# Ordering of the reads of the node-sum PSUM banks in the first edge phase

A Trainium2 kernel in raw Bass, reviewed for correctness before it was run.

## The reference

~~~python
import numpy as np
import jax
import jax.numpy as jnp
def _softmax(x, axis=-1):
    return jax.nn.softmax(x, axis=axis)
def _gelu(x):
    return jax.nn.gelu(x, approximate=True)
def _silu(x):
    return jax.nn.silu(x)
def _sigmoid(x):
    return jax.nn.sigmoid(x)
def _layernorm(x, axis=-1, eps=1e-05):
    m = jnp.mean(x, axis=axis, keepdims=True)
    v = jnp.var(x, axis=axis, keepdims=True)
    return (x - m) / jnp.sqrt(v + eps)
def _scatter_add(tgt, idx, src, axis=0):
    return tgt.at[idx].add(src)
def _segment_sum(src, seg, n):
    return jax.ops.segment_sum(src, seg, n)
kernel_name = 'mk_gnn_preln_d2_gnn_r32_193b51'
def setup_inputs(seed: int=0):
    np.random.seed(seed)
    _w = jnp.asarray
    def _rec_inputs():
        import jax
        import jax.numpy as jnp
        _gk = jax.random.key(seed)
        x = -0.0005121 + 1.001 * jax.random.normal(jax.random.fold_in(_gk, 1), (50000, 64), jnp.float32)
        _s = jax.random.randint(jax.random.fold_in(_gk, 2), (25000,), 0, 50000, jnp.int32)
        _d = jax.random.randint(jax.random.fold_in(_gk, 3), (25000,), 0, 50000, jnp.int32)
        _loop = jnp.arange(50000, dtype=jnp.int32)
        src = jnp.concatenate([_s, _d, _loop])
        dst = jnp.concatenate([_d, _s, _loop])
        _o = jnp.argsort(dst, stable=True)
        src = src[_o]
        dst = dst[_o]
        return (x, src, dst)
    x, src, dst = _rec_inputs()
    def _L0_gnn_setup():
        import jax, jax.numpy as jnp
        import numpy as np
        N_NODES = 50000
        N_EDGES = 25000
        DIM_IN = 64
        DIM_HID = 128
        DIM_OUT = 64
        def _linear_init(key, fan_in, fan_out):
            kw, kb = jax.random.split(key)
            bound = 1.0 / np.sqrt(fan_in)
            W = jax.random.uniform(kw, (fan_in, fan_out), minval=-bound, maxval=bound, dtype=jnp.float32)
            b = jax.random.uniform(kb, (fan_out,), minval=-bound, maxval=bound, dtype=jnp.float32)
            return (W, b)
        key = jax.random.key(seed)
        kx, ke, k0, k1, k2 = jax.random.split(key, 5)
        x = jax.random.normal(kx, (N_NODES, DIM_IN), dtype=jnp.float32)
        edge_idx = jax.random.randint(ke, (2, N_EDGES), 0, N_NODES, dtype=jnp.int64)
        W0, b0 = _linear_init(k0, 2 * DIM_IN, DIM_HID)
        W1, b1 = _linear_init(k1, DIM_HID, DIM_HID)
        W2, b2 = _linear_init(k2, DIM_HID, DIM_OUT)
        return {'x': x, 'edge_idx': edge_idx, 'W0': W0, 'b0': b0, 'W1': W1, 'b1': b1, 'W2': W2, 'b2': b2}
    _L0_gnn_all = _L0_gnn_setup()
    _L0_gnn_in = {k: v for k, v in _L0_gnn_all.items() if k in ('W0', 'b0', 'W1', 'b1', 'W2', 'b2')}
    del _L0_gnn_all
    def _L1_gnn_setup():
        import jax, jax.numpy as jnp
        import numpy as np
        N_NODES = 50000
        N_EDGES = 25000
        D = 64
        EPS_GIN = 0.0
        BN_EPS = 1e-05
        key = jax.random.key(seed)
        ks = jax.random.split(key, 9)
        h = jax.random.normal(ks[0], (N_NODES, D), dtype=jnp.float32)
        src = jax.random.randint(ks[1], (N_EDGES,), 0, N_NODES, dtype=jnp.int64)
        dst = jax.random.randint(ks[2], (N_EDGES,), 0, N_NODES, dtype=jnp.int64)
        s = 1.0 / np.sqrt(D)
        W1 = jax.random.uniform(ks[3], (D, D), jnp.float32, -s, s)
        b1 = jax.random.uniform(ks[4], (D,), jnp.float32, -s, s)
        W2 = jax.random.uniform(ks[5], (D, D), jnp.float32, -s, s)
        b2 = jax.random.uniform(ks[6], (D,), jnp.float32, -s, s)
        gamma = jnp.ones((D,), jnp.float32)
        beta = jnp.zeros((D,), jnp.float32)
        return {'h': h, 'W1': W1, 'b1': b1, 'W2': W2, 'b2': b2, 'gamma': gamma, 'beta': beta, 'src': src, 'dst': dst}
    _L1_gnn_all = _L1_gnn_setup()
    _L1_gnn_in = {k: v for k, v in _L1_gnn_all.items() if k in ('W1', 'b1', 'W2', 'b2', 'gamma', 'beta')}
    del _L1_gnn_all
    return {'x': x, 'src': src, 'dst': dst, 'L0_gnn_W0': _L0_gnn_in['W0'], 'L0_gnn_b0': _L0_gnn_in['b0'], 'L0_gnn_W1': _L0_gnn_in['W1'], 'L0_gnn_b1': _L0_gnn_in['b1'], 'L0_gnn_W2': _L0_gnn_in['W2'], 'L0_gnn_b2': _L0_gnn_in['b2'], 'L1_gnn_W1': _L1_gnn_in['W1'], 'L1_gnn_b1': _L1_gnn_in['b1'], 'L1_gnn_W2': _L1_gnn_in['W2'], 'L1_gnn_b2': _L1_gnn_in['b2'], 'L1_gnn_gamma': _L1_gnn_in['gamma'], 'L1_gnn_beta': _L1_gnn_in['beta']}
def reference(x, src, dst, L0_gnn_W0, L0_gnn_b0, L0_gnn_W1, L0_gnn_b1, L0_gnn_W2, L0_gnn_b2, L1_gnn_W1, L1_gnn_b1, L1_gnn_W2, L1_gnn_b2, L1_gnn_gamma, L1_gnn_beta):
    import jax
    import jax.numpy as jnp
    def _L0_gnn_ref(x, edge_idx, W0, b0, W1, b1, W2, b2):
        import jax, jax.numpy as jnp
        import numpy as np
        N_NODES = 50000
        N_EDGES = 25000
        DIM_IN = 64
        DIM_HID = 128
        DIM_OUT = 64
        def _linear_init(key, fan_in, fan_out):
            kw, kb = jax.random.split(key)
            bound = 1.0 / np.sqrt(fan_in)
            W = jax.random.uniform(kw, (fan_in, fan_out), minval=-bound, maxval=bound, dtype=jnp.float32)
            b = jax.random.uniform(kb, (fan_out,), minval=-bound, maxval=bound, dtype=jnp.float32)
            return (W, b)
        row, col = (edge_idx[0], edge_idx[1])
        h = jnp.concatenate([x[row], x[col]], axis=-1)
        h = jax.nn.softplus(h @ W0 + b0)
        h = jax.nn.softplus(h @ W1 + b1)
        h = h @ W2 + b2
        return jax.ops.segment_sum(h, row, num_segments=x.shape[0])
    def _L1_gnn_ref(h, W1, b1, W2, b2, gamma, beta, src, dst):
        import jax, jax.numpy as jnp
        import numpy as np
        N_NODES = 50000
        N_EDGES = 25000
        D = 64
        EPS_GIN = 0.0
        BN_EPS = 1e-05
        n = h.shape[0]
        neigh = jax.ops.segment_sum(h[src], dst, num_segments=n)
        z = (1.0 + EPS_GIN) * h + neigh
        z = jnp.maximum(z @ W1 + b1, 0.0) @ W2 + b2
        mean = jnp.mean(z, axis=0)
        var = jnp.var(z, axis=0)
        z = (z - mean) * jax.lax.rsqrt(var + BN_EPS) * gamma + beta
        z = jnp.maximum(z, 0.0)
        z = h + z
        return z
    edge_index = jnp.stack([src, dst])
    h = jnp.maximum(_layernorm(x, axis=-1), 0.0)
    x = x + _L0_gnn_ref(h, edge_index, L0_gnn_W0, L0_gnn_b0, L0_gnn_W1, L0_gnn_b1, L0_gnn_W2, L0_gnn_b2)
    h = jnp.maximum(_layernorm(x, axis=-1), 0.0)
    x = x + _L1_gnn_ref(h, L1_gnn_W1, L1_gnn_b1, L1_gnn_W2, L1_gnn_b2, L1_gnn_gamma, L1_gnn_beta, src, dst)
    return x
_drawn_inputs = setup_inputs
def setup_inputs(seed=0):
    import zlib
    import numpy as np
    out = dict(_drawn_inputs(seed))
    spreads = {'L1_gnn_gamma': (1.0, 0.2), 'L1_gnn_beta': (0.0, 0.1)}
    factors = {'L0_gnn_b0': 8.0, 'L1_gnn_b1': 2.816, 'L1_gnn_b2': 8.0}
    for name, (base, spread) in spreads.items():
        noise = np.random.default_rng([zlib.crc32(name.encode()), seed]).standard_normal(out[name].shape)
        drawn = base * np.exp(spread * noise) if base else spread * noise
        out[name] = jnp.asarray(drawn.astype(out[name].dtype))
    for name, factor in factors.items():
        out[name] = (out[name] * factor).astype(out[name].dtype)
    return out
~~~

## The kernel before

This version failed with a data race:

~~~text
PsumBankConflict: PSUM bank conflict (core 0): Activation READ(node_sums0) and the earlier DVE READ(node_sums0) both use PSUM bank 4, partitions 0-31, and nothing orders them: the earlier instruction is DVE instruction #434 and engine Activation is only synchronized with DVE instructions through #433. Two engines may not access one 2048-byte PSUM bank within the same 32-partition quadrant at the same time, reads included and whether or not their bytes overlap (here partitions 0-127 on DVE and 0-127 on Activation): the bank is one single-ported RAM per partition and the hardware does not arbitrate. On trn2 the NEFF runs to completion and NRT reports TRAINIUM_NC_ERROR_TYPE_PSUM_COLLISION (NRT_EXEC_COMPLETED_WITH_ERR, code 1004), a colliding read can return corrupted data and a colliding Activation or DVE write is mostly dropped; measured for every pairing of a PE write, an Activation read or write and a DVE read or write in one block, clean across quadrants and across banks. Order the two with a semaphore wait, or put them on different banks. (neuron-cc's scheduler fences such pairs, in a pass concourse does not run; Tile serializes the accesses to each PSUM bank.)
Prior Instruction I-2246 : DVE TensorTensor wait:S[fast0_x_loaded_0]>=16 out=[dt.float32@fast0_total_0_set:[[512, 128], [1, 512]]] in=[dt.float32@node_sums0_set:[[1024, 128], [512, 2], [80, 4], [1, 64]], dt.float32@fast0_x_rows_0_set:[[512, 128], [1, 512]]] op=AluOpType.add  update:S[fast0_total_ready]++1
[cut]
~~~

Parts that the change does not touch are left out, as marked.

~~~python
import concourse.bass as bass
import concourse.mybir as mybir
from contextlib import ExitStack
F32 = mybir.dt.float32
F16 = mybir.dt.float16
I32 = mybir.dt.int32
BF16 = mybir.dt.bfloat16
ALU = mybir.AluOpType
ACT = mybir.ActivationFunctionType
AX = mybir.AxisListType
EXP_LN_SET = "natural_log_exp_and_others"
LN_EPS = 1e-5
BN_EPS = 1e-5
SOFTPLUS_CLAMP = 40.0
EXP_CLAMP = 2.3538526683702e17
RING = 4
def rounds(engine, stages, total, ring=RING):
    last = total + max(lag for lag, _ in stages)
    def step(u, turn, static):
        for lag, body in stages:
            v = u - lag
            slot, t = v % ring, turn + v // ring
# ... lines 23 to 47 left out
def gnn_program(nc, x, src, dst, w0, b0, w1, b1, w2, b2, g_w1, g_b1, g_w2, g_b2, gamma, beta, out):
    N, D = x.shape
    E = src.shape[0]
    HID = w0.shape[1]
    P = 128
    SUBS = 8
    NB = P * SUBS
    BLOCKS = -(-N // NB)
    LAST = BLOCKS - 1
    TAIL = N - LAST * NB
    ROWS = BLOCKS * NB
    BW = SUBS * D
    HALF = SUBS // 2
    TW = HALF * P
    CT = 9
    GT = 3
    GK = CT // GT
    FW = GT * P
    TILES_ALL = BLOCKS * CT
    RAW = -(-(NB + CT * P) // P)
    SURVEY_P = 125
    COLS = E // SURVEY_P
    FIELDS = 5
    PAD = -(-RAW * P // (SURVEY_P * 2)) * SURVEY_P * 2
    SLOTS = 16
    MW = D + SLOTS
    assert HID == 2 * D == 128 and E == COLS * SURVEY_P and TAIL % SUBS == 0 and HALF * P < TAIL
    assert (TAIL - HALF * P) % HALF == 0 and TILES_ALL < 2048 and N < 2048 * 2048
    h0_t = nc.dram_tensor("h0_table", [ROWS, D], F32).ap()
    h1_t = nc.dram_tensor("h1_neighbours_table", [ROWS, MW], F32).ap()
    r_t = nc.dram_tensor("x1_plus_h1", [ROWS, D], F32).ap()
    edge_fields = nc.dram_tensor("edge_fields", [E + PAD, FIELDS], F16).ap()
    with ExitStack() as ctx:
        def sb(name, shape, dt=F32):
            return ctx.enter_context(nc.sbuf_tensor(name, shape, dt))
        def sem(name):
            return ctx.enter_context(nc.semaphore(name))
        def phase_semaphores(phase, prefix):
# ... lines 86 to 90 left out
            def take(name):
                taken.append(nc.alloc_semaphore(f"{prefix}_{name}"))
# ... lines 93 to 134 left out
        banks = [ctx.enter_context(nc.psum_tensor(f"bank{i}", [128, 512], F32)) for i in range(4)]
        node_sums = [ctx.enter_context(nc.psum_tensor(f"node_sums{i}", [128, 1024], F32)) for i in range(2)]
# ... lines 137 to 141 left out
        with ExitStack() as ph, nc.Block("setup") as block:
            w0_parts = [ph.enter_context(nc.sbuf_tensor(f"w0_part{k}", [128, HID], F32)) for k in range(2)]
            b2_parts = [ph.enter_context(nc.sbuf_tensor(f"b2_part{k}", [128, D], BF16)) for k in range(3)]
            b2_left = [ph.enter_context(nc.sbuf_tensor(f"b2_left{k}", [128, D], F32)) for k in range(2)]
# ... lines 146 to 170 left out
            def _(dve):
                V = nc.vector
# ... lines 173 to 227 left out
        def survey():
            P_ = SURVEY_P
            with ExitStack() as ph:
                def whole(n, dt=F32):
                    return ph.enter_context(nc.sbuf_tensor(f"survey_{n}", [P_, COLS], dt))
                def small(n, w=1, p=P_):
                    return ph.enter_context(nc.sbuf_tensor(f"survey_{n}", [p, w], F32))
# ... lines 235 to 240 left out
                fields = ph.enter_context(nc.sbuf_tensor("survey_fields", [P_, COLS, FIELDS], F16))
                pad = ph.enter_context(nc.sbuf_tensor("survey_pad", [P_, PAD // P_ * FIELDS], F16))
                later = small("later", 128, 128)
                end_of_all = ph.enter_context(nc.sbuf_tensor("survey_end_of_all", [1, 1], I32))
# ... lines 245 to 253 left out
                UPTO, SEAM, FAULTS, PLACED = "upto", "seam", "faults", "placed"
                at_step = {}
                with nc.Block("survey") as block:
                    @block.vector
                    def _(dve):
# ... lines 259 to 265 left out
                        V = nc.vector
# ... lines 267 to 373 left out
        def prepare():
            K = 3
            with ExitStack() as ph:
                def t(n, shape, k=RING, dt=F32):
                    return [ph.enter_context(nc.sbuf_tensor(f"prep_{n}_{i}", shape, dt)) for i in range(k)]
# ... lines 379 to 396 left out
                with nc.Block("prepare") as block:
# ... lines 398 to 416 left out
                    def _(pool):
                        G = nc.gpsimd
# ... lines 419 to 439 left out
                    def _(dve):
                        V = nc.vector
# ... lines 442 to 500 left out
                    def _(act):
                        A = nc.scalar.activation
# ... lines 503 to 526 left out
        UNITS = (("own", 0), ("own", 1), ("far", 0), ("far", 1), ("far", 2))
        NU = len(UNITS)
        windows = [(max(0, c - 1), min(SUBS - 1, c + 1) + 1) for c in range(CT)]
        def edges0():
            LAG = 2
            with ExitStack() as ph:
                def t(n, shape, k, dt=F32):
                    return [ph.enter_context(nc.sbuf_tensor(f"fast0_{n}_{i}", shape, dt)) for i in range(k)]
                s = phase_semaphores(ph, "fast0")
                gather_i = t("gather_i", [128, 2 * CT], 2, I32)
                gathered = t("gathered", [128, GT * 2 * D], 2 * GK)
                hot = t("hot", [128, GT * FW], 2 * GK)
                own_rows, x_rows = (t(n, [128, BW], 2) for n in ("own_rows", "x_rows"))
                in_t, e1, h1, e2, h2 = (t(n, [128, 512], 2) for n in ("in_t", "e1", "h1", "e2", "h2"))
# ... lines 541 to 544 left out
                rows_loaded, x_loaded, h1_stored, x1_stored = (
                    [s(f"{n}_{i}") for i in range(2)] for n in ("rows_loaded", "x_loaded", "h1_stored", "x1_stored"))
                gather_done = [s(f"gather_done_{i}") for i in range(2 * GK)]
                (idx_ready, turned, in_ready, pre1_done, e1_ready, m1_ready, l1_ready, h1_ready, pre2_done, e2_ready,
                 m2_ready, l2_ready, h2_ready, raw_done, message_ready, marks_ready, hot_ready, merged) = (
                     s(n) for n in ("idx_ready", "turned", "in_ready", "pre1_done", "e1_ready", "m1_ready", "l1_ready",
                                    "h1_ready", "pre2_done", "e2_ready", "m2_ready", "l2_ready", "h2_ready", "raw_done",
                                    "message_ready", "marks_ready", "hot_ready", "merged"))
                (total_ready, neighbours_ready, sum_done, mean_done, centred_done, squared_done, var_done, log_done,
                 rstd_done, normed_done, x1_ready) = (s(n) for n in (
                     "total_ready", "neighbours_ready", "sum_done", "mean_done", "centred_done", "squared_done",
                     "var_done", "log_done", "rstd_done", "normed_done", "x1_ready"))
                ps_in, ps_1, ps_2, ps_raw = banks[0:4]
# ... lines 558 to 574 left out
                with nc.Block("edges0") as block:
                    @block.sync
                    def _(sp):
# ... lines 578 to 581 left out
                        def load_x(b, q, turn):
                            wait_from(sp, total_ready, b - 1, passed_sp)
                            if is_last(b):
                                full, left = TAIL // P, TAIL % P
# ... lines 586 to 607 left out
                    def _(pool):
                        def gather(k):
                            def body(b, q, turn):
                                slot = q * GK + k
                                if k == 0:
                                    hold(pool, idx_ready, b + 1, passed_pool)
# ... lines 614 to 622 left out
                            return body
                        rounds(pool, [(0, gather(k)) for k in range(GK)], BLOCKS, 2)
                    @block.vector
                    def _(dve):
                        V = nc.vector
                        def indices(b, q, turn):
                            for k in range(GK):
                                wait_from(dve, gather_done[q * GK + k], 96 * turn)
                            V.tensor_copy(gather_i[q][:, :], far_idx[:, bass.ds(b * CT * 2, CT * 2)])\
                             .then_inc(idx_ready, 1)
# ... lines 633 to 646 left out
                        def one_hot(k):
                            def body(b, q, turn):
                                wait_from(dve, merged, GK * (b - 2) + k + 1)
                                for j in range(GT):
                                    lo, hi = windows[k * GT + j]
                                    last = V.tensor_scalar(
                                        hot[q * GK + k][:, j * FW:j * FW + (hi - lo) * P], iota_row[:, lo * P:hi * P],
                                        far_local[:, bass.ds(b * CT + k * GT + j, 1)], None, ALU.is_equal)
                                last.then_inc(hot_ready, 1)
                            return body
                        def marks(b, q, turn):
                            wait_from(dve, merged, GK * (b - 1))
                            V.tensor_tensor(groups(message[q][:, :], MW)[:, :, D:MW],
                                            slot_hot[:, :].unsqueeze(1).to_broadcast([128, CT, SLOTS]),
                                            src_mark[:, bass.ds(b * CT, CT)].unsqueeze(2).to_broadcast([128, CT, SLOTS]),
                                            ALU.mult).then_inc(marks_ready, 1)
                        def add_sums(b, q, turn):
                            dve.wait_ge(merged, GK * (b + 1))
                            dve.wait_ge(x_loaded[q], 16 * (turn + 1) + (16 if is_last(b) else 0))
                            wait_from(dve, x1_ready, b - 1)
                            V.tensor_tensor(total[q][:, :].rearrange("p (h s f) -> p h s f", h=2, f=D),
                                            sums_of(q, slice(0, D)),
                                            x_rows[q][:, :].rearrange("p (h s f) -> p h s f", h=2, f=D),
                                            ALU.add).then_inc(total_ready, 1)
                        def sum_columns(b, q, turn):
                            dve.wait_ge(total_ready, b + 1)
                            V.tensor_reduce(mean[q][:, :], groups(total[q][:, :], D), AX.X, ALU.add).then_inc(sum_done, 1)
                        def mean_of_sum(b, q, turn):
# ... lines 675 to 700 left out
                        for i in range(NU):
                            p = (i - 1) % NU
                            own_lag, p_lag = LAG, LAG - (i - 1) // NU
                            stages += [(own_lag, clamp(i, e1, e1_ready, m1_ready)),
                                       (p_lag, clamp(p, e2, e2_ready, m2_ready))]
                            stages += [(LAG if i < GK else lag, body) for lag, body in before[i]]
                            stages += [(own_lag, softplus(i, ps_1, b0_s, e1, l1_ready, h1, pre2_done, h1_ready)),
                                       (p_lag, softplus(p, ps_2, b1_s, e2, l2_ready, h2, raw_done, h2_ready))]
# ... lines 709 to 711 left out
                    def _(pe):
                        M, T = nc.tensor.matmul, nc.tensor.transpose
                        def turn_rows(i):
                            kind, k = UNITS[i]
                            def body(b, q, turn):
                                if kind == "own":
                                    pe.wait_ge(rows_loaded[q], 16 * (turn + 1))
                                else:
                                    pe.wait_ge(gather_done[q * GK + k], 96 * (turn + 1))
                                wait_from(pe, in_ready, NU * b + i)
                                if kind == "own":
                                    for j in range(HALF // 2):
                                        at = (k * HALF + 2 * j) * D
                                        last = T(ps_in[:, j * P:(j + 1) * P], own_rows[q][:, at:at + 2 * D], ident[:, :])
                                else:
                                    for j in range(GT):
                                        last = T(ps_in[:, j * P:(j + 1) * P],
                                                 gathered[q * GK + k][:, 2 * j * D:2 * (j + 1) * D], ident[:, :])
                                last.then_inc(turned, 1)
                            return body
                        def layer1(i):
                            def body(b, q, turn):
                                pe.wait_ge(in_ready, NU * b + i + 1)
                                wait_from(pe, h1_ready, NU * b + i)
                                at = slot_of(i, q)
                                if is_far(i):
                                    last = M(ps_1[:, 0:FW], w0_s[:, :], in_t[at][:, 0:FW], start=True, stop=True)
                                else:
                                    w = HALF // 2 * P
                                    for h in range(2):
                                        last = M(ps_1[:, h * w:(h + 1) * w], w0_own[:, h * HID:(h + 1) * HID],
                                                 in_t[at][:, 0:w], start=True, stop=True)
                                last.then_inc(pre1_done, 1)
                            return body
                        def layer2(i):
                            def body(b, q, turn):
                                pe.wait_ge(h1_ready, NU * b + i + 1)
                                wait_from(pe, h2_ready, NU * b + i)
                                w, at = width(i), slot_of(i, q)
                                M(ps_2[:, 0:w], w1_s[:, :], h1[at][:, 0:w], start=True, stop=True).then_inc(pre2_done, 1)
                            return body
                        def layer3(i):
                            kind, k = UNITS[i]
                            def body(b, q, turn):
                                pe.wait_ge(h2_ready, NU * b + i + 1)
                                at = slot_of(i, q)
                                if kind == "own":
                                    if k == 0:
                                        wait_from(pe, total_ready, b - 1)
                                        wait_from(pe, neighbours_ready, b - 1)
                                    M(node_sums[q][:, k * 512:k * 512 + HALF * MW], ones_b[:, :], b2_rows[:, :],
                                      start=True, stop=False, skip_group_check=True)
                                    for j in range(HALF):
                                        col = (j % 2 * (HALF // 2) + j // 2) * P
                                        to = sub_at(k * HALF + j)
                                        last = M(node_sums[q][:, to:to + D], h2[at][:, col:col + P], w2_s[:, :],
                                                 start=False, stop=False, skip_group_check=True)
                                else:
                                    wait_from(pe, message_ready, GK * b + k)
                                    M(groups(ps_raw[:, 0:GT * D], D), ones_b[:, :],
                                      groups(b2_rows[:, :], MW)[:, 0:GT, 0:D], start=True, stop=False, skip_group_check=True)
                                    for j in range(GT):
                                        last = M(ps_raw[:, j * D:(j + 1) * D], h2[at][:, j * P:(j + 1) * P], w2_s[:, :],
                                                 start=False, stop=True, skip_group_check=True)
                                last.then_inc(raw_done, 1)
                            return body
                        def merge(k):
                            def body(b, q, turn):
                                pe.wait_ge(message_ready, GK * b + k + 1)
                                pe.wait_ge(hot_ready, GK * b + k + 1)
                                pe.wait_ge(marks_ready, b + 1)
                                for j in range(GT):
                                    c = k * GT + j
                                    lo, hi = windows[c]
                                    for sub in range(lo, hi):
                                        at, to = j * FW + (sub - lo) * P, sub_at(sub)
                                        last = M(node_sums[q][:, to:to + MW], hot[q * GK + k][:, at:at + P],
                                                 message[q][:, c * MW:(c + 1) * MW], start=False,
                                                 stop=(k == GK - 1 and j == GT - 1 and sub == hi - 1),
                                                 skip_group_check=True)
                                last.then_inc(merged, 1)
                            return body
                        def order(i, unit):
                            out = [(0, layer1(i)), (1, layer2(unit(1))), (2, layer3(unit(2))), (-1, turn_rows(unit(-1)))]
                            if is_far(unit(3)):
                                out.append((3, merge(UNITS[unit(3)][1])))
                            return out
                        rounds(pe, unit_stages(order, LAG), BLOCKS, 2)
                    @block.scalar
                    def _(act):
                        A = nc.scalar.activation
                        def take_in(i):
                            def body(b, q, turn):
                                act.wait_ge(turned, NU * b + i + 1)
                                wait_from(act, pre1_done, NU * b + i - 1)
                                w, at = (FW if is_far(i) else HALF // 2 * P), slot_of(i, q)
                                A(in_t[at][:, 0:w], ps_in[:, 0:w], ACT.Copy).then_inc(in_ready, 1)
                            return body
                        def exp(i, psum, b_s, pre, read, e, done):
                            def body(b, q, turn):
                                act.wait_ge(pre, NU * b + i + 1)
                                wait_from(act, read, NU * b + i - 1)
                                w, at = width(i), slot_of(i, q)
                                A(e[at][:, 0:w], psum[:, 0:w], ACT.Exp, bias=b_s[:, :]).then_inc(done, 1)
                            return body
                        def ln(i, ready, e, done):
                            def body(b, q, turn):
                                act.wait_ge(ready, NU * b + i + 1)
                                w, at = width(i), slot_of(i, q)
                                A(e[at][:, 0:w], e[at][:, 0:w], ACT.Ln, bias=1.0).then_inc(done, 1)
                            return body
                        def move(k):
                            def body(b, q, turn):
                                act.wait_ge(raw_done, NU * b + UNITS.index(("far", k)) + 1)
                                wait_from(act, merged, GK * (b - 2) + k + 1)
                                A(groups(message[q][:, :], MW)[:, k * GT:(k + 1) * GT, 0:D],
                                  groups(ps_raw[:, 0:GT * D], D), ACT.Copy).then_inc(message_ready, 1)
                            return body
                        def neighbours(b, q, turn):
                            act.wait_ge(merged, GK * (b + 1))
                            wait_from(act, h1_stored[q], 16 * turn)
                            for h in range(2):
                                last = A(groups(h1_rows[q][:, :], MW)[:, h * HALF:(h + 1) * HALF, D:MW],
                                         sums_of(q, slice(D, MW))[:, h], ACT.Copy)
                            last.then_inc(neighbours_ready, 1)
                        def square(b, q, turn):
                            act.wait_ge(centred_done, b + 1)
                            wait_from(act, var_done, b - 1)
                            A(squared[q][:, :], centred[q][:, :], ACT.Square).then_inc(squared_done, 1)
                        def log_variance(b, q, turn):
                            act.wait_ge(var_done, b + 1)
                            A(log_var[q][:, :], var[q][:, :], ACT.Ln, bias=ln_eps[:, :], scale=1.0 / D)\
                                .then_inc(log_done, 1)
                        def invert(b, q, turn):
                            act.wait_ge(log_done, b + 1)
                            wait_from(act, normed_done, b - 1)
                            A(rstd[q][:, :], log_var[q][:, :], ACT.Exp, scale=-0.5).then_inc(rstd_done, 1)
                        def order(i, unit):
                            p = unit(1)
                            out = [(0, exp(i, ps_1, b0_s, pre1_done, h1_ready, e1, e1_ready)),
                                   (1, exp(p, ps_2, b1_s, pre2_done, h2_ready, e2, e2_ready))]
                            if i == 0:
                                out.append((NU * 2, square))
                            out += [(0, ln(i, m1_ready, e1, l1_ready)), (1, ln(p, m2_ready, e2, l2_ready))]
                            if is_far(unit(2)):
                                out.append((2, move(UNITS[unit(2)][1])))
                            out.append((-1, take_in(unit(-1))))
                            if i == 0:
                                out.append((NU * 2, log_variance))
                            if i == 1:
                                out.insert(2, (NU * 2 + 1, invert))
                            if i == 3:
                                out.append((NU + 3, neighbours))
                            return out
                        act.preload_act_table_set(EXP_LN_SET)
                        rounds(act, unit_stages(order, LAG), BLOCKS, 2)
        def edges1():
            cuts = []
            for c, (lo, hi) in enumerate(windows):
                cuts.append([(h, max(lo, h * HALF), min(hi, (h + 1) * HALF)) for h in range(2)
                             if max(lo, h * HALF) < min(hi, (h + 1) * HALF)])
            with ExitStack() as ph:
                def t(n, shape, k=2, dt=F32):
                    return [ph.enter_context(nc.sbuf_tensor(f"fast1_{n}_{i}", shape, dt)) for i in range(k)]
                s = phase_semaphores(ph, "fast1")
                index_i = t("index_i", [128, CT], RING, I32)
                gathered = t("gathered", [128, CT * MW], RING)
                hot = t("hot", [128, CT * FW])
                self_rows = t("self_rows", [128, SUBS * MW], RING)
                z_in, hid = t("z_in", [128, TW]), t("hid", [128, TW])
                marks_twice, equal = t("marks_twice", [128, SUBS * 2 * SLOTS]), t("equal", [128, CT * SLOTS])
                gather_done, self_loaded = ([s(f"{n}_{i}") for i in range(RING)] for n in ("gather_done", "self_loaded"))
                (index_ready, hot_ready, nodes_summed, z_in_ready, pre_done, hid_ready, post_done,
                 z_ready, stats_done, matched, doubled, paired) = (s(n) for n in (
                     "index_ready", "hot_ready", "nodes_summed", "z_in_ready", "pre_done",
                     "hid_ready", "post_done", "z_ready", "stats_done", "matched", "doubled", "paired"))
                with nc.Block("edges1") as block:
                    @block.sync
                    def _(sp):
                        def load(b, q, turn):
                            wait_from(sp, nodes_summed, b - RING + 1, passed_sp)
                            wait_from(sp, paired, b - RING + 1, passed_sp)
                            sp.dma_start(groups(self_rows[q][:, :], MW), h1_t[bass.ds(b * NB, NB), :]
                                         .rearrange("(s p) f -> p s f", p=P)).then_inc(self_loaded[q], 16)
                        rounds(sp, [(0, load)], BLOCKS)
                    @block.gpsimd
                    def _(pool):
                        def gather(b, q, turn):
                            hold(pool, index_ready, b + 1, passed_pool)
                            wait_from(pool, nodes_summed, b - RING + 1, passed_pool)
                            wait_from(pool, matched, b - RING + 1, passed_pool)
                            for c in range(CT):
                                pool.indirect_dma_start(
                                    gathered[q][:, c * MW:(c + 1) * MW], None, h1_t,
                                    bass.IndirectOffsetOnAxis(ap=index_i[q][:, c:c + 1], axis=0))\
                                    .then_inc(gather_done[q], 16)
                        rounds(pool, [(0, gather)], BLOCKS)
                    @block.vector
                    def _(dve):
                        V = nc.vector
                        idx = far_idx[:, :].rearrange("p (n k) -> p n k", k=2)
                        def index(b, q, turn):
                            wait_from(dve, gather_done[q], 16 * CT * turn)
                            V.tensor_copy(index_i[q][:, :], idx[:, bass.ds(b * CT, CT), 0]).then_inc(index_ready, 1)
                        def one_hot(b, q, turn):
                            wait_from(dve, nodes_summed, b - 1)
                            for c, (lo, hi) in enumerate(windows):
                                last = V.tensor_scalar(
                                    hot[q % 2][:, c * FW:c * FW + (hi - lo) * P], iota_row[:, lo * P:hi * P],
                                    far_local[:, bass.ds(b * CT + c, 1)], None, ALU.is_equal)
                            last.then_inc(hot_ready, 1)
                        def match(b, q, turn):
                            dve.wait_ge(gather_done[q], 16 * CT * (turn + 1))
                            V.scalar_tensor_tensor(groups(equal[0][:, :], SLOTS), groups(gathered[q][:, :], MW)[:, :, D:MW], 0.0,
                                                   dst_mark[:, bass.ds(b * CT, CT)].unsqueeze(2)
                                                   .to_broadcast([128, CT, SLOTS]),
                                                   ALU.add, ALU.is_equal,
                                                   accum_out=match_n[:, bass.ds(b, 1)]).then_inc(matched, 1)
                        def pairs(b, q, turn):
                            dve.wait_ge(doubled, b + 1)
                            marks = groups(marks_twice[q % 2][:, :], 2 * SLOTS)
                            to = groups(equal[1][:, 0:SUBS * SLOTS], SLOTS)
                            V.scalar_tensor_tensor(to, marks[:, :, 0:SLOTS], 0.5, marks[:, :, 0:SLOTS], ALU.is_gt, ALU.min,
                                                   accum_out=filled_n[:, bass.ds(b, 1)])
                            for k in range(shifts):
                                last = V.scalar_tensor_tensor(to, marks[:, :, 0:SLOTS], 0.5, marks[:, :, k + 1:k + 1 + SLOTS],
                                                              ALU.max, ALU.is_equal,
                                                              accum_out=pair_n[:, bass.ds(b * shifts + k, 1)])
                            last.then_inc(paired, 1)
                        def stats(b, q, turn):
# ... lines 942 to 1007 left out
        def verdict():
            with ExitStack() as ph:
                def t(n, w):
                    return ph.enter_context(nc.sbuf_tensor(f"verdict_{n}", [128, w], F32))
# ... lines 1012 to 1014 left out
                with nc.Block("verdict") as block:
                    @block.vector
                    def _(dve):
                        V = nc.vector
# ... lines 1019 to 1042 left out
        def finish():
            with ExitStack() as ph:
                def t(n, shape, k=RING):
                    return [ph.enter_context(nc.sbuf_tensor(f"finish_{n}_{i}", shape, F32)) for i in range(k)]
# ... lines 1047 to 1059 left out
                with nc.Block("finish_fast") as block:
# ... lines 1061 to 1068 left out
                    def _(dve):
                        nc.vector.memset(bn_eps[:, :], BN_EPS).then_inc(stat, 1)
                        V = nc.vector
# ... lines 1072 to 1139 left out
        def general_path():
            P = 125
            TILES = 4
            ACCS = 2
            BLOCKS = N // (P * SUBS)
            COLS = E // P
            GROUPS = COLS // TILES
            PAIRS = SUBS // 2
            TW = PAIRS * P
            GW = TILES * P
            NB = P * SUBS
            assert N == BLOCKS * P * SUBS and E == COLS * P and COLS == GROUPS * TILES
            hidden1_t = nc.dram_tensor("h1_table", [N, D], F32).ap()
            acc0 = [nc.dram_tensor(f"acc0_{k}", [N + 128, D], F32).ap() for k in range(ACCS)]
            acc1 = [nc.dram_tensor(f"acc1_{k}", [N + 128, D], F32).ap() for k in range(ACCS)]
# ... lines 1155 to 1179 left out
            def norm_phase(name, sources, table, residual, zeroed, zero_wait=None):
                with ExitStack() as ph:
                    def t(n, shape, k=RING):
                        return [ph.enter_context(nc.sbuf_tensor(f"{name}_{n}_{i}", shape, F32)) for i in range(k)]
# ... lines 1184 to 1311 left out
            def edge_phase(name, table, seg_s, accs, mlp):
                with ExitStack() as ph:
                    def t(n, shape, k=RING, dt=F32):
                        return [ph.enter_context(nc.sbuf_tensor(f"{name}_{n}_{i}", shape, dt)) for i in range(k)]
# ... lines 1316 to 1318 left out
                    SIDES = 2 if mlp else 1
                    W = SIDES * D
# ... lines 1321 to 1330 left out
                    acc_done = [s(f"acc_done_{k}") for k in range(ACCS)]
                    merged, summed_ready = s("merged"), s("summed_ready")
                    gathered_used = s("gathered_used")
                    if mlp:
# ... lines 1335 to 1342 left out
                    SCATTER_LAG = 2
                    COMPUTE_LAG = 2
                    def tiles(ap, w):
                        return ap.rearrange("p (j w) -> p j w", w=w)
                    with nc.Block(name) as block:
                        @block.gpsimd
                        def _(pool):
                            def gather(j):
                                def body(g, q, turn):
                                    if j == 0:
                                        hold(pool, indices_ready, g + 1, passed_pool)
                                        wait_from(pool, gathered_used if mlp else merged, g - RING + 1, passed_pool)
                                    for side in range(SIDES):
                                        idx = (src_i, dst_i)[side][q][:, j:j + 1]
# ... lines 1357 to 1380 left out
                        def _(dve):
# ... lines 1382 to 1389 left out
                            def repeats(g, q, turn):
                                r = q % 2
                                dve.wait_ge(seg_spread, g + 1)
                                wait_from(dve, merged, g - 1)
                                nc.vector.tensor_tensor(
                                    tiles(same[r][:, :], P), tiles(ps_seg[0:P, 0:GW], P),
# ... lines 1396 to 1441 left out
                        def _(pe):
# ... lines 1443 to 1469 left out
                            def merge(g, q, turn):
# ... lines 1471 to 1477 left out
                                for j in range(TILES):
                                    last = nc.tensor.matmul(ps_sum[0:P, j * D:(j + 1) * D],
                                                            same[q % 2][:, j * P:(j + 1) * P],
                                                            rows_in[:, j * D:(j + 1) * D], start=True, stop=True)
                                last.then_inc(merged, 1)
                            stages = [(COMPUTE_LAG, spread)]
                            if mlp:
# ... lines 1485 to 1487 left out
                        def _(act):
# ... lines 1489 to 1498 left out
                            def move(g, q, turn):
                                act.wait_ge(merged, g + 1)
                                for k in range(ACCS):
                                    wait_from(act, acc_done[k], 16 * (g - RING + 1) * (TILES // ACCS))
# ... lines 1503 to 1508 left out
            def node_phase():
                with ExitStack() as ph:
                    def t(n, shape, k=RING):
                        return [ph.enter_context(nc.sbuf_tensor(f"node_{n}_{i}", shape, F32)) for i in range(k)]
# ... lines 1513 to 1591 left out
            with ExitStack() as ph:
                def t(n, shape, k=RING):
                    return [ph.enter_context(nc.sbuf_tensor(f"last_{n}_{i}", shape, F32)) for i in range(k)]
# ... lines 1595 to 1684 left out
_INS = ["x", "src", "dst", "L0_gnn_W0", "L0_gnn_b0", "L0_gnn_W1", "L0_gnn_b1", "L0_gnn_W2", "L0_gnn_b2",
        "L1_gnn_W1", "L1_gnn_b1", "L1_gnn_W2", "L1_gnn_b2", "L1_gnn_gamma", "L1_gnn_beta"]
def kernel(**inputs):
# ... lines 1688 to 1693 left out
    for name in _INS:
        a = _np.ascontiguousarray(inputs[name])
        arrays[f"in_{name}"] = a
        args.append(nc.dram_tensor(f"in_{name}", a.shape, _mybir.dt.from_np(a.dtype), kind="ExternalInput").ap())
    shape = inputs["x"].shape
    args.append(nc.dram_tensor("out_0", shape, _mybir.dt.float32, kind="ExternalOutput").ap())
# ... lines 1700 to 1703 left out
~~~

## The change

In `edges0` the finished sums of a block sit in `node_sums[q]`. The Vector engine reads the feature columns in `add_sums`, and the Activation engine reads the slot columns in `neighbours`. The change makes `neighbours` wait for `total_ready` of its block instead of `merged`, so the two readers of a PSUM bank take turns. Because `add_sums` itself waits for `merged`, the new wait still covers the matmuls that fill the banks.

~~~diff
--- before.py
+++ after.py
@@ -827,9 +827,9 @@
                                 A(groups(message[q][:, :], MW)[:, k * GT:(k + 1) * GT, 0:D],
                                   groups(ps_raw[:, 0:GT * D], D), ACT.Copy).then_inc(message_ready, 1)
                             return body
                         def neighbours(b, q, turn):
-                            act.wait_ge(merged, GK * (b + 1))
+                            act.wait_ge(total_ready, b + 1)
                             wait_from(act, h1_stored[q], 16 * turn)
                             for h in range(2):
                                 last = A(groups(h1_rows[q][:, :], MW)[:, h * HALF:(h + 1) * HALF, D:MW],
                                          sums_of(q, slice(D, MW))[:, h], ACT.Copy)
~~~

## The check

The check is the build for the chip, then a run in the instruction-level simulator with its race detector on. The run must end, and the outputs must be finite and agree with the reference within bounds. The ways it can end:

A. it passes
B. a data race: two accesses to the same memory (SBUF, PSUM or DRAM) that nothing orders, a PSUM bank conflict among them
C. a semaphore race: a wait that different increments can meet, or an increment or clear that is not ordered with a wait and can change what the wait sees
D. deadlock or hang: instructions wait on each other for ever, whether the build finds the cycle, the simulator stops, or the run times out
E. NaN or inf turns up in an output or on the way
F. wrong values: finite, but they differ from the reference by more than the check allows
G. a read of memory that was never written or still holds another tile's data, or an access out of bounds
H. the build refuses the kernel: no space, an operand or instruction that the hardware rules do not allow, or a check of the builder such as low-precision accumulation
I. the chip stops the program with an error

## The review, before the run

**The reported pair.** `add_sums(b)` waits `dve.wait_ge(merged, GK * (b + 1))`, reads both banks of `node_sums[q]`, and increments `total_ready` when it completes. `neighbours(b)` now waits `act.wait_ge(total_ready, b + 1)`. DVE makes the only increment, one per block in block order, so the value b+1 means exactly that `add_sums(b)` is done. The two reads are ordered.

**PE writes before the ACT read.** The direct wait on `merged` is gone, but the chain merge, `merged`, `add_sums`, `total_ready`, `neighbours` carries the same order. `move` has its own wait on `merged` and does not rely on the removed one.

**Reuse of the banks.** `node_sums` has two buffers of 4096 bytes, two banks each (4-5 and 6-7), so work on block b+1 uses other banks. Block b+2 starts in `layer3` own unit 0. It waits `total_ready` and `neighbours_ready` at (b+2)-1 = b+1, so both readers of block b are done. `add_sums(b+2)` follows those matmuls through `merged`. The two activations in `neighbours` run in order, and the last one increments.

**Deadlock, the new risk.** ACT now stalls at `neighbours(b)` until DVE reaches `add_sums(b)`. That is a cycle if any DVE instruction before `add_sums(b)` needs an ACT instruction after `neighbours(b)`.
- ACT places `neighbours` last in slot 3 at `NU + 3` = 8 units of lag. (3-8)//5 = -1, so it handles block B-1 while block B is current.
- The last merge of B-1 has lag 3 on unit 4, which is PE slot 2 of block B. It needs `move` of far 2, in ACT slot 1, and `take_in(2)`, also in slot 1.
- The DVE list `before` is hidden. If `add_sums` stood in slot 4, the clamps ahead of it would need `exp` of ACT slot 4, and the kernel would hang.
- The earlier report argues against that. ACT was synchronised with DVE through #433, and `add_sums(0)` is #434. Everything ahead of it on DVE was already in ACT's past. This fits slot 3, just after the clamp that `ln(p, m2_ready, ...)` waits for.
- The report also calls the DVE read the earlier one, so `add_sums(0)` ran without needing `neighbours(0)`.
- In later blocks the extra DVE stages need `square`, `log_variance` and `invert`, which ACT runs in slots 0 and 1.

**SP path.** `add_sums(b)` also waits for `x_loaded[q]`. `load_x(b)` waits for `total_ready` at b-1, which is block b-2. The store of `h1_rows` for block b needs normalised rows that already follow `add_sums(b)`, so it cannot be ahead of `load_x(b)` in a working order. No new cycle appears.

**SBUF.** `neighbours` writes columns D:MW of `h1_rows[q]` and still waits `h1_stored[q]` at `16 * turn`, which covers the store of block b-2. This is unchanged.

**Other banks read by two engines.**
- `ps_1`: `exp`, then `ln`, then DVE softplus, then `h1_ready`, then the next `layer1`. Ordered.
- `ps_2`: the same chain through `h2_ready`. Ordered.
- `ps_in` and `ps_raw`: ACT is the only reader shown, and PE waits `in_ready` and `message_ready`. Ordered.

**Semaphore counts.** `total_ready` ends at 49 with one producer. ACT is only an added waiter inside the same block, so the phase clear is not affected by what is visible.

**Shapes, operands, numerics.** No operand, access pattern or dtype changes. PSUM contents and arithmetic are the same.

**Least trust.** The hidden order of `before[3]` and `before[4]` in steady state deserves the least trust. Next is the code after the earlier stopping point: the later blocks of `edges0`, then `edges1` and `finish`, which this version had not yet shown to be free of conflicts. An unseen ACT and DVE pair on one bank in `edges1` is the main alternative.

Chances: A 80, B 9, C 1, D 5, E 1, F 2, G 1, H 0.5, I 0.5.

Forecast: A

## The result

The version failed with a data race.

~~~text
RaceCondition: Single-core race (core 0)
WRITE(fast1_equal_1) without proper synchronization with prior op WRITE(fast1_equal_1) which is DVE instruction #2263, but this WRITE is only synchronized with DVE instructions through #2262.
Prior Instruction I-5673 : DVE TensorScalarPtr wait:S[fast1_doubled]>=1 out=[dt.float32@fast1_equal_1_set:[[144, 128], [1, 128]], dt.float32@filled_n_set:[[49, 128], [1, 1]]] in=[dt.float32@fast1_marks_twice_0_set:[[256, 128], [32, 8], [1, 16]], 0.5, dt.float32@fast1_marks_twice_0_set:[[256, 128], [32, 8], [1, 16]]] op0=AluOpType.is_gt reverse0=False op1=AluOpType.min reverse1=False apply_transpose=False is_tensor_scalar_addr=False is_scalar_tensor_tensor=True is_tensor_tensor_scan=False negate_second_output=False 
Current Instruction I-5674 : DVE TensorScalarPtr out=[dt.float32@fast1_equal_1_set:[[144, 128], [1, 128]], dt.float32@pair_n_set:[[392, 128], [1, 1]]] in=[dt.float32@fast1_marks_twice_0_set:[[256, 128], [32, 8], [1, 16]], 0.5, dt.float32@fast1_marks_twice_0_set+1:[[256, 128], [32, 8], [1, 16]]] op0=AluOpType.max reverse0=False op1=AluOpType.is_equal reverse1=False apply_transpose=False is_tensor_scalar_addr=False is_scalar_tensor_tensor=True is_tensor_tensor_scan=False negate_second_output=False 
~~~

## The repair

A later version passed the same check. Against the failing version:

~~~diff
--- before.py
+++ after.py
@@ -873,19 +873,20 @@
             with ExitStack() as ph:
                 def t(n, shape, k=2, dt=F32):
                     return [ph.enter_context(nc.sbuf_tensor(f"fast1_{n}_{i}", shape, dt)) for i in range(k)]
                 s = phase_semaphores(ph, "fast1")
                 index_i = t("index_i", [128, CT], RING, I32)
                 gathered = t("gathered", [128, CT * MW], RING)
                 hot = t("hot", [128, CT * FW])
                 self_rows = t("self_rows", [128, SUBS * MW], RING)
                 z_in, hid = t("z_in", [128, TW]), t("hid", [128, TW])
-                marks_twice, equal = t("marks_twice", [128, SUBS * 2 * SLOTS]), t("equal", [128, CT * SLOTS])
+                marks_twice = t("marks_twice", [128, SUBS * 2 * SLOTS])
+                equal, equal_pair = t("equal", [128, CT * SLOTS], 1)[0], t("equal_pair", [128, SUBS * SLOTS], shifts + 1)
                 gather_done, self_loaded = ([s(f"{n}_{i}") for i in range(RING)] for n in ("gather_done", "self_loaded"))
                 (index_ready, hot_ready, nodes_summed, z_in_ready, pre_done, hid_ready, post_done,
                  z_ready, stats_done, matched, doubled, paired) = (s(n) for n in (
                      "index_ready", "hot_ready", "nodes_summed", "z_in_ready", "pre_done",
                      "hid_ready", "post_done", "z_ready", "stats_done", "matched", "doubled", "paired"))
                 with nc.Block("edges1") as block:
                     @block.sync
                     def _(sp):
                         def load(b, q, turn):
@@ -916,31 +917,33 @@
                         def one_hot(b, q, turn):
                             wait_from(dve, nodes_summed, b - 1)
                             for c, (lo, hi) in enumerate(windows):
                                 last = V.tensor_scalar(
                                     hot[q % 2][:, c * FW:c * FW + (hi - lo) * P], iota_row[:, lo * P:hi * P],
                                     far_local[:, bass.ds(b * CT + c, 1)], None, ALU.is_equal)
                             last.then_inc(hot_ready, 1)
                         def match(b, q, turn):
                             dve.wait_ge(gather_done[q], 16 * CT * (turn + 1))
-                            V.scalar_tensor_tensor(groups(equal[0][:, :], SLOTS), groups(gathered[q][:, :], MW)[:, :, D:MW], 0.0,
+                            wait_from(dve, matched, b)
+                            V.scalar_tensor_tensor(groups(equal[:, :], SLOTS), groups(gathered[q][:, :], MW)[:, :, D:MW], 0.0,
                                                    dst_mark[:, bass.ds(b * CT, CT)].unsqueeze(2)
                                                    .to_broadcast([128, CT, SLOTS]),
                                                    ALU.add, ALU.is_equal,
                                                    accum_out=match_n[:, bass.ds(b, 1)]).then_inc(matched, 1)
                         def pairs(b, q, turn):
                             dve.wait_ge(doubled, b + 1)
                             marks = groups(marks_twice[q % 2][:, :], 2 * SLOTS)
-                            to = groups(equal[1][:, 0:SUBS * SLOTS], SLOTS)
-                            V.scalar_tensor_tensor(to, marks[:, :, 0:SLOTS], 0.5, marks[:, :, 0:SLOTS], ALU.is_gt, ALU.min,
+                            wait_from(dve, paired, b)
+                            V.scalar_tensor_tensor(groups(equal_pair[shifts][:, :], SLOTS), marks[:, :, 0:SLOTS], 0.5, marks[:, :, 0:SLOTS], ALU.is_gt, ALU.min,
                                                    accum_out=filled_n[:, bass.ds(b, 1)])
                             for k in range(shifts):
-                                last = V.scalar_tensor_tensor(to, marks[:, :, 0:SLOTS], 0.5, marks[:, :, k + 1:k + 1 + SLOTS],
+                                last = V.scalar_tensor_tensor(groups(equal_pair[k][:, :], SLOTS), marks[:, :, 0:SLOTS], 0.5,
+                                                              marks[:, :, k + 1:k + 1 + SLOTS],
                                                               ALU.max, ALU.is_equal,
                                                               accum_out=pair_n[:, bass.ds(b * shifts + k, 1)])
                             last.then_inc(paired, 1)
                         def stats(b, q, turn):
                             dve.wait_ge(z_ready, b + 1)
                             if is_last(b):
                                 V.bn_stats(z_stats[0:D, b * 6:(b + 1) * 6], z_t[0:D, b * TW:(b + 1) * TW])
                                 V.bn_stats(z_stats[D:128, b * 6:(b + 1) * 6], z_t[D:128, b * TW:b * TW + TAIL - TW])\
                                  .then_inc(stats_done, 1)
~~~

## Which parts matter

Each of these was run through the same check:

- only the part of the repair at lines 882 to 882 (from `marks_twice, equal = t("marks_twice", [128, SUBS * 2 * SLOTS]), t("equ`) of the failing version: was refused by the build ("IndexError: too many indices for AP: access pattern is 1-dimensional, but 2 were indexed /   line 951, in _: rounds(dve, [(0, index), (1, one_hot), (2, pairs), (2, match), (4, stats)], BLOCKS) /   line 31, in rounds: step(u, turn, True)")
- the repair without its part at lines 925 to 925 (from `V.scalar_tensor_tensor(groups(equal[0][:, :], SLOTS), groups(gathered[`) of the failing version: was refused by the build ("IndexError: too many indices for AP: access pattern is 1-dimensional, but 2 were indexed /   line 952, in _: rounds(dve, [(0, index), (1, one_hot), (2, pairs), (2, match), (4, stats)], BLOCKS) /   line 31, in rounds: step(u, turn, True)")
- the repair without its part at lines 933 to 937 (from `to = groups(equal[1][:, 0:SUBS * SLOTS], SLOTS)`) of the failing version: was refused by the build ("IndexError: too many indices for AP: access pattern is 1-dimensional, but 2 were indexed /   line 952, in _: rounds(dve, [(0, index), (1, one_hot), (2, pairs), (2, match), (4, stats)], BLOCKS) /   line 31, in rounds: step(u, turn, True)")

## Why

The fault is in `pairs` of `edges1`, which the change does not touch. `to = groups(equal[1][:, 0:SUBS * SLOTS], SLOTS)` names one scratch region. The first `V.scalar_tensor_tensor(to, ...)` writes all of it and carries no `then_inc`. The loop `for k in range(shifts):` then writes the same `to` again on every turn, with no wait in between. The only wait in the body is `dve.wait_ge(doubled, b + 1)` at the top, and the only increment is `last.then_inc(paired, 1)` after the loop.

The message fits the first execution of this body. The prior instruction waits for `S[fast1_doubled]>=1`, so b + 1 = 1 and b = 0. It uses op0 `is_gt` with op1 `min` and accumulates into `filled_n`, so it is the instruction before the loop. The current one uses `max` with `is_equal`, accumulates into `pair_n`, and reads `marks_twice_0` from offset 1. Since `k + 1` is 1, this is k = 0. Both write `[[144, 128], [1, 128]]` of `fast1_equal_1`, which is SUBS * SLOTS = 8 * 16 = 128 columns.

The prior write is DVE #2263 and the current one is synchronised only through #2262. For these two DVE writes, being on the same engine, in program order, did not count as order for the detector.

By the same code, k = 1 overwrites k = 0, and so on. `pair_n` is 392 wide and there are 49 blocks, so `shifts` is apparently 8. That would give eight adjacent overwrites per block. The simulator stopped at the first.

The earlier version stopped in `edges0`, so its run never got here. With `act.wait_ge(total_ready, b + 1)` the PSUM conflict was not reported again and the run reached `edges1`. The change did its job and exposed a fault that was already there.

In the repair, `equal_pair` has `shifts + 1` buffers. The first instruction writes `equal_pair[shifts]` and turn k writes `equal_pair[k]`. Within one block no two of these instructions share a destination, which removes the reported overlap. `wait_from(dve, paired, b)` makes block b wait until `pairs` of the earlier blocks has signalled, which covers reuse of the buffers from block to block. This is a cure: the writes no longer overlap within a block, and they are ordered between blocks.

`wait_from(dve, matched, b)` in `match` gives the same order to the single `equal` buffer, which `match` rewrites every block. It has nothing to do with the reported pair, because `match` wrote `equal[0]`, not `equal[1]`. Turning `equal` into one tensor only follows from moving `pairs` elsewhere.

The runs of parts do not separate these lines. All three were refused with "IndexError: too many indices for AP", because some line still indexed `equal` as a list after it had become one tensor. They say nothing about the race.

Three things stay open. One is whether the separate buffers alone would pass without the two new waits. Another is whether the detector would have reported `match` against `match` of the block before. The third is what rule gives "through #2262". None of these was run.

## On a chip

Probably no harm to the result: the overwritten scratch appears to be dead data, since every instruction's useful output goes to its own `accum_out` column, and the repaired version builds with `equal` no longer a list. The Trainium skill, "VectorE: DVE Perf Modes", measures stale same-engine reads after writes when no semaphore stands between two consecutive DVE ops, but it gives no measurement for two writes, so the chip's behaviour here rests on the code and not on a measurement.

## The review in hindsight

The work on the changed line held: the two PSUM reads were ordered, and the run went past `edges0` without a deadlock.

The forecast failed on scope. The review said the code after the earlier stopping point, "the later blocks of `edges0`, then `edges1` and `finish`", had "not yet shown to be free of conflicts". The only race it then named there was "An unseen ACT and DVE pair on one bank in `edges1`". It named no pair within one engine and no SBUF scratch there. The SBUF paragraph checked only `h1_rows`.

The body of `pairs` is printed in full. Listing the destination of each instruction shows `to` written before the loop and again on every turn, with a single `then_inc` at the end. `sum_columns` gave the hint that DVE does not order itself here: it waits `dve.wait_ge(total_ready, b + 1)` on a semaphore that DVE's own `add_sums` raises. The chance of 9 for B was far too low for code that the earlier version's run had not reached.

## What to carry to other kernels

When a version stopped at a race, everything that runs after that point is untested by that run, so a correct fix of the reported pair is no evidence about later phases. Read those phases as new code. In hand-synchronised code, list the destination of every DVE instruction, and where two consecutive ones write the same scratch, look for a semaphore or separate buffers: the detector reported such a pair here although only `accum_out` appears to matter.
